# A change to a kernel

A Trainium2 kernel in raw Bass. Each change is traced through the code before it is run; then its result is given, and at the end why.

## The inputs

From the reference program:

~~~python
kernel_name = 'mk_xattn_ffn_d2_seqx_r4_6f47c1'
~~~

The reference program's inputs, by name, type and shape:

~~~text
x: float32 [16, 256, 512]
ctx_2048: float32 [16, 256, 512]
L0_xattn_Wi: float32 [1536, 16]
L0_xattn_bi: float32 [16]
L0_xattn_Wf: float32 [1536, 16]
L0_xattn_bf: float32 [16]
L0_xattn_ln_scale: float32 [512]
L0_ffn_gate_weight: float32 [32, 512]
L0_ffn_gate_up_proj: float32 [32, 384, 512]
L0_ffn_down_proj: float32 [32, 512, 192]
L0_ffn_merge_groups: int32 [32]
L0_ffn_dominant_experts: int32 [8]
L1_xattn_ssm_kernel: float32 [32, 512]
L1_xattn_D: float32 [32]
L1_ffn_gate_w: float32 [512, 7]
L1_ffn_expert_bias: float32 [7]
L1_ffn_shared_w1: float32 [1, 512, 512]
L1_ffn_shared_w2: float32 [1, 256, 512]
L1_ffn_routed_w1: float32 [7, 512, 512]
L1_ffn_routed_w2: float32 [7, 256, 512]
~~~

## The kernel

This version passes the check below. Parts that the changes do not touch are left out, as marked.

~~~python
import itertools
from contextlib import ExitStack
import concourse.bass as bass
from concourse import mybir
F32 = mybir.dt.float32
BF16 = mybir.dt.bfloat16
I32 = mybir.dt.int32
U32 = mybir.dt.uint32
F32R = mybir.dt.float32r
ALU = mybir.AluOpType
ACT = mybir.ActivationFunctionType
AX = mybir.AxisListType.X
P = 128
BANK = 512
class Queue:
    def __init__(self, engine, step):
        self.run, self.step, self.steps, self.passed = engine, step, 0, {}
    def wait_ge(self, sem, value):
        if value > self.passed.get(id(sem), 0):
            self.run.wait_ge(sem, value)
            self.passed[id(sem)] = value
    def settle(self, ins):
        ins.then_inc(self.step, 1)
        self.steps += 1
        self.wait_ge(self.step, self.steps)
class Banks:
    def __init__(self, filled, emptied):
        self.filled, self.emptied = filled, emptied
# ... lines 29 to 32 left out
    def at(self, *key):
        bank, n = self.place[key]
        return bank, self.filled[bank], self.emptied[bank], n
# ... lines 36 to 48 left out
def build_program(nc, io, shapes):
    B, S, D = shapes["x"]
    T = B * S
    KT = D // P
    NH = shapes["bi"][0]
    DH = D // NH
    NE, NG = shapes["gate_weight"][0], shapes["dominant"][0]
# ... lines 56 to 61 left out
    TOKT = T // P
    ST = S // P
# ... lines 64 to 67 left out
    VW = DH + 1
    GH = NG // 2
    JH = GH * FI // P
    PAIRS = NH // 2
# ... lines 72 to 74 left out
    with main:
        named = {}
        def signal(name):
            if name not in named:
                named[name] = main.enter_context(nc.semaphore(name))
            return named[name]
# ... lines 81 to 84 left out
        sp = Queue(nc.sync, signal("sp_step"))
        psum = main.enter_context(nc.psum_tensor("psum", [P, 8 * BANK], F32))
        bank_t = [psum[:, i * BANK:(i + 1) * BANK] for i in range(8)]
        banks = Banks([signal(f"bank{i}_filled") for i in range(8)], [signal(f"bank{i}_emptied") for i in range(8)])
# ... lines 89 to 94 left out
        def sbuf(ctx, name, shape, dt=F32):
            return ctx.enter_context(nc.sbuf_tensor(name, shape, dt))
        ident = sbuf(main, "ident", [P, P])
# ... lines 98 to 103 left out
        ident_made = signal("ident_made")
        dve.run.memset(minus_half[:, :], -0.5)
        dve.run.memset(ident[:, :], 0.0).then_inc(ident_zeroed, 1)
        pool.wait_ge(ident_zeroed, 1)
        pool.run.affine_select(out=ident[:, :], in_=ident[:, :], compare_op=ALU.not_equal,
                               fill=1.0, base=0, pattern=[[-1, P]], channel_multiplier=1).then_inc(ident_made, 1)
        pool.wait_ge(ident_made, 1)
        pe.wait_ge(ident_made, 1)
        ln_variance = signal("ln_variance")
        ln_inverse = signal("ln_inverse")
        norms = itertools.count(1)
        def norm_statistics(src, n, at=0):
# ... lines 116 to 122 left out
        def norm_inverse(n, nth, at=0):
# ... lines 124 to 130 left out
        with both:
# ... lines 132 to 217 left out
            def gate_up_high(b, half, jl):
# ... lines 219 to 223 left out
                act.run.copy(a_t[0][:, jl, :], th[jl % 2][:, :]).then_inc(act_high, 1)
            def gate_up_dve(b, half, jl):
# ... lines 226 to 231 left out
                dve.run.tensor_tensor(tj, tj, t5, ALU.mult).then_inc(emptied, 1)
                dve.wait_ge(emptied, n + 1)
            def share_dve(b, half, jl):
# ... lines 235 to 237 left out
                dve.run.scalar_tensor_tensor(tj, tj, 0.5, bank_t[bank][:, 0:S], ALU.mult, ALU.mult).then_inc(emptied, 1)
            def gate_low_dve(b, half, jl):
# ... lines 240 to 244 left out
                dve.run.tensor_tensor(a_t[1][:, jl, :], tj, a_t[0][:, jl, :].bitcast(F32), ALU.subtract).then_inc(act_low, 1)
            def down_pe(b, half, i):
# ... lines 247 to 249 left out
                for jl in range(JH):
                    pe.wait_ge(act_low, (half * B + b) * JH + jl + 1)
# ... lines 252 to 259 left out
            with one:
# ... lines 261 to 266 stand in the diff
                ln_s = sb1("ln_s", [P, D])
# ... lines 268 to 274 stand in the diff
                pick = sb1("pick", [P, 2, NI], BF16)
                zero = sb1("zero_f", [NH, S])
                XB = ST * D
                RAW = KT * 2 * FI
# ... lines 279 to 290 stand in the diff
                starts = [i * RAW for i in range(GH)] + [late_at + i * RAW for i in range(JH // PER)]
                stages2 = [spare[:, at_:at_ + RAW] for at_ in starts]
                fg = sb1("fg", [NH, S])
                ig = sb1("ig", [NH, S])
# ... lines 295 to 297 left out
                parts = sb1("parts", [GW, 3, S], BF16)
                mg = [sb1(f"mg{i}", [P, 2, S], BF16) for i in range(2)]
                h_t = sb1("h_t", [P, ST, NH, VW])
                us = sb1("us", [P, ST, NH, DH])
# ... lines 302 to 307 stand in the diff
                top = sb1("top", [P, ST, 8])
                nmx = sb1("nmx", [P, ST])
                ex = sb1("ex", [P, ST, NE])
                rep = sb1("rep", [P, ST, NE])
# ... lines 312 to 316 left out
                wr_raw = hs[:, n_if:n_if + KT * NE].rearrange("p (k n) -> p k n", k=KT)
                ht = h_t[:, :, :, :].rearrange("p t h c -> p (t h c)")
                pad, lag0, dskip = ht[0:CH, 0:P], ht[0:CH, P:P + 8], ht[0:CH, P + 8:P + 9]
                xp = [us[:, :, :, :].rearrange("p t h c -> p t (h c)"), hsq[:, :, :, :].rearrange("p t h c -> p t (h c)"), x_t[2]]
                xn3 = spare[:, 0:XB].rearrange("p (t d) -> p t d", t=ST)
                xn3_t = [spare[:, (1 + i) * XB:(2 + i) * XB].rearrange("p (k n) -> p k n", k=KT) for i in range(2)]
                stage2_loaded = [signal(f"stage2_loaded{i}") for i in range(len(stages2))]
# ... lines 324 to 329 stand in the diff
                    if b:
                        key = ("gate_up", b - 2, 1, JH - 1) if b >= 2 else ("gate_up", B - 1, 0, JH - 1)
# ... lines 332 to 336 left out
                def fetch_partial(b):
                    sp.wait_ge(x_moved[b % 4], 32 * (b // 4 + 1))
                    if b < 2:
                        sp.wait_ge(xn_ready, B)
                    elif b == 2:
                        sp.wait_ge(x_moved[2], 32 * len(range(2, B, 4)))
# ... lines 343 to 347 left out
                c_loaded = signal("c_loaded")
# ... lines 349 to 356 left out
                patterns_made = signal("patterns_made")
# ... lines 358 to 363 stand in the diff
                xn_ready = signal("xn_ready")
# ... lines 365 to 367 left out
                norm_log = signal("norm_log")
# ... lines 369 to 371 left out
                masked = signal("masked")
# ... lines 373 to 378 stand in the diff
                h_inverse = signal("h_inverse")
                xt_high = signal("xt_high")
# ... lines 381 to 407 stand in the diff
                    if b == B:
                        order.append(("fetch_weights", b))
                    for n, slot in enumerate(slots(b)):
                        for stage in slot:
                            if b == B + 1 and stage[0] == "down" and stage[2] == 0:
                                order += [("weights2", i) for i in range(GH)]
                            if 0 <= stage[1] < B:
                                order.append(stage)
                        if b < 2 and n % 2 and 3 * b + n // 2 < GH + JH // PER and n < 6:
                            order.append(("weights", 3 * b + n // 2))
# ... lines 418 to 428 stand in the diff
                    elif name == "gate_up":
                        banks.plan((name, b, 0, at[0]), 5 + (at[0] % 2 if b >= B - 2 else at[0] == 1))
                    elif name == "share":
# ... lines 432 to 436 left out
                def pair_filled(engine, n):
                    if n >= 0:
                        bank, filled, emptied, m = banks.at("weighted", n % PAIRS, n // PAIRS)
                        engine.wait_ge(filled, m + 1)
                def head_rows(h):
                    return slice(h % 4 * DH, (h % 4 + 1) * DH)
                def tensor_attention():
                    pe.wait_ge(setup_made, 1)
# ... lines 445 to 448 left out
                    def all_emptied(stage, b):
                        for t in range(ST):
                            bank, filled, emptied, n = banks.at(stage, b, t)
                            pe.wait_ge(emptied, n + 1)
                    def blocks(bank, piece):
                        a = bank[:, 0:3 * P].rearrange("p (a c) -> p a c", a=3)
                        return a[:, 0:3:2, :] if piece == 0 else a[:, 1, :]
# ... lines 456 to 464 left out
                    def decays(b, p, piece):
# ... lines 466 to 477 left out
                    for name, b, *at in order:
                        if name == "turn_query":
# ... lines 480 to 484 left out
                            for k in range(KT):
# ... lines 486 to 508 stand in the diff
                            pe.wait_ge(emptied, n)
                            pe.wait_ge(norm_log, b + 1)
# ... lines 511 to 523 left out
                        elif name == "step":
# ... lines 525 to 532 left out
                            for piece in range(2):
                                if s > 0:
                                    scores(b, s - 1, piece)
                                if s < PAIRS:
                                    decays(b, s, piece)
                        elif name == "weighted":
# ... lines 539 to 552 stand in the diff
                            bank, filled, emptied, n = banks.at(name, b, i)
                            pe.wait_ge(emptied, n)
# ... lines 555 to 591 left out
                def scalar_attention():
                    act.wait_ge(router_loaded, 64)
                    act.run.copy(w_router[0][:, :, :], wr_raw[:, :, :]).then_inc(router_high, 1)
                    pieces = dict(weight_pieces(0, stages))
                    pieces2 = dict(weight_pieces(1, stages2))
                    for name, b, *at in order:
                        if name == "weights2":
# ... lines 599 to 602 left out
                            for src, parts_ in pieces2[b]:
                                act.run.copy(parts_[0], src).then_inc(weight_high, 1)
                        elif name == "weights":
                            act.wait_ge(stage_loaded[0], loaded_by(b, 1))
                            for src, parts_ in pieces[b]:
                                act.run.copy(parts_[0], src).then_inc(weight_high, 1)
                        elif name == "turn_query":
                            t = at[0]
                            bank, filled, emptied, n = banks.at(name, b, t)
# ... lines 612 to 625 stand in the diff
                        elif name == "norms":
                            bank, filled, emptied, n = banks.at(name, b)
# ... lines 628 to 631 left out
                        elif name == "rows":
                            bank, filled, emptied, n = banks.at(name, b)
                            act.wait_ge(filled, n + 1)
                            act.wait_ge(decay_made, 2 * PAIRS * (b - 1))
                            act.run.copy(mg[b % 2][:, :, :], bank_t[bank].rearrange("p (a n) -> p a n", a=2)).then_inc(emptied, 1)
                        elif name == "step" and at[0] < PAIRS:
                            n = b * PAIRS + at[0]
                            act.wait_ge(decay_made, 2 * (n + 1))
                            pair_filled(act, n - 3)
                            act.run.activation(e_t[n % 3][:, :, :], psum[:, 0:2 * BANK].rearrange(
                                "p (j c) -> p j c", j=2)[:, :, 0:3 * P], ACT.Exp).then_inc(decay_exp, 1)
                        elif name == "weighted":
# ... lines 644 to 659 stand in the diff
                            bank, filled, emptied, n = banks.at(name, b, i)
                            act.wait_ge(filled, n + 1)
                            act.wait_ge(xt_stored, 32 * b)
                            act.run.copy(xn_t1[0][:, :, i * P:(i + 1) * P],
                                         bank_t[bank].rearrange("p (k n) -> p k n", k=KT)).then_inc(xt_high, 1)
                        elif name == "router":
                            bank, filled, emptied, n = banks.at(name, b)
                            act.wait_ge(filled, n + 1)
                            act.run.copy(lgt_s[:, :], bank_t[bank][0:NE, 0:S]).then_inc(emptied, 1)
# ... lines 669 to 681 left out
                def vector_attention():
                    def per_head(a):
                        return a[:, :, :].unsqueeze(3).broadcast_to([P, ST, NH, DH])
# ... lines 685 to 701 stand in the diff
                        for c in range(3):
                            dve.run.tensor_copy(
                                row_of[:, a, c, :].rearrange("p (r n) -> p r n", n=DH)[:, :, c * NI:(c + 1) * NI],
# ... lines 705 to 709 left out
                    for lo in (0, NH):
                        at_ = 32 if lo else 0
# ... lines 712 to 714 left out
                    ins.then_inc(setup_made, 1)
                    dve.wait_ge(router_loaded, 64)
                    dve.settle(dve.run.tensor_copy(merge_f[:, :], merge_i[:, :]))
# ... lines 718 to 724 stand in the diff
                    dve.wait_ge(ssm_loaded, 32)
                    dve.settle(dve.run.memset(pad, 0.0))
# ... lines 727 to 729 left out
                    for name, b, *at in order:
                        x = x_t[b % 4]
                        if name == "weights2":
                            dve.wait_ge(stage2_loaded[b], loaded_by(b, len(stages2)))
                            for m, (src, parts_) in enumerate(pieces2[b]):
                                dve.wait_ge(weight_high, SPLITS + splits_before(b) + m + 1)
                                dve.run.tensor_tensor(parts_[1], src, parts_[0].bitcast(F32), ALU.subtract).then_inc(weight_low, 1)
                        elif name == "weights":
                            dve.wait_ge(stage_loaded[0], loaded_by(b, 1))
                            for m, (src, parts_) in enumerate(pieces[b]):
                                dve.wait_ge(weight_high, splits_before(b) + m + 1)
                                dve.run.tensor_tensor(parts_[1], src, parts_[0].bitcast(F32), ALU.subtract).then_inc(weight_low, 1)
# ... lines 742 to 744 left out
                        elif name == "apply_x":
                            dve.wait_ge(ln_inverse, norm_no["normalise_x", b])
# ... lines 747 to 753 left out
                        elif name == "gates":
                            bank, filled, emptied, n = banks.at(name, b)
# ... lines 756 to 765 stand in the diff
                                for key in (("norms", b - 1), ("rows", b - 1)):
                                    bank, filled, emptied, n = banks.at(*key)
                                    dve.wait_ge(filled, n + 1)
                            dve.settle(dve.run.scalar_tensor_tensor(la[:, :], fg[:, :], 0.0, la[:, :], ALU.min, ALU.subtract))
                            dve.settle(dve.run.tensor_tensor_scan(fg[:, :], la[:, :], zero[:, :], 0.0, ALU.add, ALU.add))
                            dve.settle(dve.run.tensor_tensor(gm[0:NH, :], ig[:, :], fg[:, :], ALU.subtract))
                            dve.settle(dve.run.tensor_tensor_scan(gm[32:32 + NH, :], gm[0:NH, :], gm[0:NH, :], -3.0e38,
                                                                  ALU.max, ALU.max))
                            dve.run.scalar_tensor_tensor(nm[:, :], fg[:, :], -1.0, gm[32:32 + NH, :], ALU.mult,
                                                         ALU.subtract).then_inc(norm_log, 1)
                        elif name == "parts":
                            dve.wait_ge(norm_log, b + 1)
                            for c in range(3):
                                ins = dve.run.tensor_copy(parts[:, c, :], gm[:, :])
# ... lines 780 to 784 left out
                        elif name == "step" and at[0] > 0:
# ... lines 786 to 788 left out
                            c = e_t[n % 3][:, :, :]
# ... lines 790 to 796 stand in the diff
                            total = h_t[:, :, :, ones_col]
                            dve.settle(dve.run.scalar_tensor_tensor(den[:, :, :], total, -1.0, total, ALU.mult, ALU.max))
# ... lines 799 to 802 left out
                        elif name == "spread":
                            dve.wait_ge(h_squared, b + 1)
                            dve.settle(dve.run.tensor_reduce(va[:, :, :], hsq[:, :, :, :], AX, ALU.add))
                            dve.run.scalar_tensor_tensor(va[:, :, :], va[:, :, :], 1.0 / DH, den[:, :, :], ALU.mult,
                                                         ALU.add).then_inc(h_summed, 1)
# ... lines 808 to 815 left out
                        elif name == "normalise":
                            dve.wait_ge(ln_inverse, norm_no["statistics", b])
# ... lines 818 to 824 left out
                        elif name == "turn_x":
# ... lines 826 to 829 left out
                            dve.run.tensor_tensor(xn_t1[1][:, :, i * P:(i + 1) * P],
                                                  bank_t[bank].rearrange("p (k n) -> p k n", k=KT),
                                                  xn_t1[0][:, :, i * P:(i + 1) * P].bitcast(F32), ALU.subtract).then_inc(emptied, 1)
                        elif name == "logits":
# ... lines 834 to 837 left out
                            dve.run.tensor_tensor(lg[:, :, :], tv, nmx[:, :].unsqueeze(2).broadcast_to([P, ST, NE]),
                                                  ALU.subtract).then_inc(emptied, 1)
# ... lines 840 to 871 left out
                def gpsimd_attention():
# ... lines 873 to 877 left out
                    for name, b, *at in order:
                        if name == "normalise_x":
# ... lines 880 to 885 stand in the diff
                            diag = e_t[n % 3][:, :, 0:2 * P]
# ... lines 887 to 895 stand in the diff
                        elif name == "spread":
                            pool.wait_ge(h_summed, b + 1)
# ... lines 898 to 900 left out
                def sync_attention():
                    def load_batch(b):
# ... lines 903 to 907 left out
                        if b >= 2:
                            sp.wait_ge(score_made, 2 * PAIRS * (b - 1))
                        sp.run.dma_start(c_t[b % 2][:, :, :], ctr[:, :, b * S:(b + 1) * S]).then_inc(c_loaded, 16)
                    sp.run.dma_start(wif_raw[:, :, :, :], io["w_if"].rearrange("(c k p) n -> p c k n", p=P, c=3)
                                     ).then_inc(gate_w_loaded, 16)
                    sp.run.dma_start(b_if[0:NH, :], io["bi"].rearrange("(n a) -> n a", a=1)).then_inc(gate_w_loaded, 16)
                    sp.run.dma_start(b_if[32:32 + NH, :], io["bf"].rearrange("(n a) -> n a", a=1)).then_inc(gate_w_loaded, 16)
# ... lines 915 to 917 left out
                    for name, b, *at in order:
                        if name == "load":
                            load_batch(b)
                            if b == 0:
                                sp.run.dma_start(dom[:, :], io["dominant"].rearrange("(a n) -> a n", a=1)).then_inc(dom_loaded, 16)
# ... lines 923 to 927 left out
                                sp.run.dma_start(lag0, io["ssm"][:, 0:8]).then_inc(ssm_loaded, 16)
                                sp.run.dma_start(dskip, io["skip"].rearrange("(n a) -> n a", a=1)).then_inc(ssm_loaded, 16)
# ... lines 930 to 935 stand in the diff
                        elif name == "fetch_weights":
                            bank, filled, emptied, n = banks.at("weighted", PAIRS - 1, B - 1)
# ... lines 938 to 986 left out
                def tensor_second():
                    pe.wait_ge(decay_exp, B * PAIRS)
                    pe.wait_ge(scored, B * PAIRS)
# ... lines 990 to 1048 left out
                def sync_second():
# ... lines 1050 to 1065 left out
                    for i in range(4):
                        sp.wait_ge(x_moved[i], 32 * len(range(i, B, 4)))
                    for i in range(3):
                        sp.wait_ge(xp_moved[i], 32 * len(range(i, B, 3)))
                    for i in range(2):
                        sp.wait_ge(q3_stored[i], 16 * len(range(i, B, 2)))
# ... lines 1072 to 1078 left out
        rows = sbuf(late, "rows", [P, TOKT, D])
# ... lines 1080 to 1096 left out
        with cc:
# ... lines 1098 to 1160 left out
            def tensor_convolution():
                for turn in turns:
# ... lines 1163 to 1166 left out
                    elif old:
                        pe.wait_ge({"tiles": tiles_added, "turn": rows_turned, "logits": logits_read}[old[0]], old[1] + 1)
# ... lines 1169 to 1204 left out
            def scalar_convolution():
# ... lines 1206 to 1224 left out
                def normalise(r):
# ... lines 1226 to 1247 left out
            def vector_convolution():
# ... lines 1249 to 1277 left out
                def statistics(r):
# ... lines 1279 to 1421 left out
        with dd:
# ... lines 1423 to 1468 left out
            spare = sbd("spare", [P, 1])
# ... lines 1470 to 1717 left out
            def scalar_late():
# ... lines 1719 to 1729 left out
                for name, *at in order:
# ... lines 1731 to 1734 left out
                    elif name == "weights":
                        n, i = at
                        src, parts = piece_of(n, i)
# ... lines 1738 to 1786 left out
            def vector_late():
# ... lines 1788 to 1806 left out
                def low_dve(call, f, c0, w):
# ... lines 1808 to 1810 left out
                    dve.run.tensor_tensor(hidden_t[1][:, f, c0:c0 + w], pr[:, 0:w], hidden_t[0][:, f, c0:c0 + w].bitcast(F32),
                                          ALU.subtract).then_inc(hidden_low, 1)
                def decide(i):
                    bank, filled, emptied, n = banks.at("total", i)
                    dve.wait_ge(filled, n + 1)
                    dve.run.tensor_scalar(refused[:, :], bank_t[bank][0:Q, 0:1], float(CAP) - 0.5, float(1 << BITS[i]),
                                          ALU.is_lt, ALU.mult).then_inc(emptied, 1)
# ... lines 1818 to 1821 left out
                for name, *at in order:
                    if name == "weights":
                        n, i = at
                        src, parts = piece_of(n, i)
                        dve.wait_ge(expert_loaded, 32 * (n + 1))
                        dve.wait_ge(expert_high, n * PIECES + i + 1)
                        dve.run.tensor_tensor(parts[1], src, parts[0].bitcast(F32), ALU.subtract).then_inc(expert_low, 1)
# ... lines 1829 to 1915 left out
                    elif name == "hot":
# ... lines 1917 to 1926 left out
                        dve.run.tensor_tensor(hot_lo[c % 2][:, :, :], slot_b[:, 0, n].unsqueeze(2).broadcast_to(shape),
                                              col_lo[:, :].unsqueeze(1).broadcast_to(shape), ALU.is_equal).then_inc(hot_made, 1)
# ... lines 1929 to 1957 left out
                    elif name == "slot_turn":
# ... lines 1959 to 1963 left out
                        dve.run.tensor_tensor(xts[e % 2][1][:, :, i * P:i * P + n],
                                              bank_t[bank].rearrange("p (k n) -> p k n", k=KT)[:, :, 0:n],
                                              xts[e % 2][0][:, :, i * P:i * P + n].bitcast(F32), ALU.subtract).then_inc(emptied, 1)
# ... lines 1967 to 1970 left out
                    elif name == "routed":
# ... lines 1972 to 1978 left out
                        dve.run.tensor_scalar(yg[i][0:n, :], bank_t[bank][0:n, :], xg[e % SETS * NT + i][0:n, D + e:D + e + 1], None,
                                              ALU.mult).then_inc(emptied, 1)
            def gpsimd_late():
# ... lines 1982 to 1997 left out
                pool.run.iota(spare[:, :], pattern=[[0, 1]], base=T, channel_multiplier=1, **exact).then_inc(route_patterns, 1)
# ... lines 1999 to 2033 left out
            def sync_late():
# ... lines 2035 to 2040 left out
                for name, *at in order:
                    if name == "weights" and at[1] == PIECES - 1 and at[0] + 1 <= ER:
                        load_expert(at[0] + 1)
                    elif name == "split" and at[0] % BLK == BLK - 1:
# ... lines 2045 to 2049 left out
                        sp.run.dma_start(rows[:, blk * BLK:(blk + 1) * BLK, :], x3b[blk]).then_inc(x3_loaded[blk % 2], 16)
# ... lines 2051 to 2055 left out
                    elif name == "out_add" and at[1] == BLK - 1:
# ... lines 2057 to 2060 left out
                        sp.run.dma_start(outb[blk], rows[:, blk * BLK:(blk + 1) * BLK, :]).then_inc(out_stored[blk // EARLY], 16)
# ... lines 2062 to 2072 left out
def kernel(**inputs):
# ... lines 2074 to 2077 left out
    B, S, D = a["x"].shape
    T = B * S
    NH = a["L0_xattn_bi"].shape[0]
    ctx = a["ctx_2048"].reshape(T, D)
    ctx_t = np.ascontiguousarray(ctx.T)
    CH = a["L1_xattn_ssm_kernel"].shape[0]
# ... lines 2084 to 2090 stand in the diff
        "gate_weight_t": np.ascontiguousarray(a["L0_ffn_gate_weight"].T),
        "gate_up_t": np.ascontiguousarray(a["L0_ffn_gate_up_proj"].transpose(0, 2, 1)),
# ... lines 2093 to 2101 left out
    io = {k: nc.dram_tensor("in_" + k, list(v.shape), mybir.dt.from_np(v.dtype), kind="ExternalInput").ap()
          for k, v in arrays.items()}
    io["out"] = nc.dram_tensor("out_x", [T + 128, D], F32, kind="ExternalOutput").ap()
# ... lines 2105 to 2110 left out
~~~

## The check

Each version is built for the chip and then run in the instruction-level simulator with its race detector on. The run must end, and the outputs must be finite and agree with the reference within bounds. A version can fail by a data race, a semaphore race, a deadlock, NaN or inf, wrong values, a read of memory that it has not written, or a refusal by the build. The simulator fills memory that was never written with NaN and refuses most reads of bytes that still belong to an earlier tile.

## Change 1, to the kernel above

~~~diff
--- before.py
+++ after.py
@@ -261,6 +261,7 @@
                 def sb1(name, shape, dt=F32):
                     return sbuf(one, name, shape, dt)
                 GW = 32 + NH
+                GROUP = 64
                 NI = NH // 4
                 w_if = sb1("w_if", [P, 2, KT, GW])
                 b_if = sb1("b_if", [GW, 1])
@@ -268,7 +269,6 @@
                 w_router = [sb1(f"w_router_{c}", [P, KT, NE], F32R) for c in "hl"]
                 merge_i = sb1("merge_i", [3 * NE, 1], I32)
                 merge_f = sb1("merge_f", [3 * NE, 1])
-                centring = sb1("centring", [P, P])
                 row_of = sb1("row_of", [GW, 2, 3, P], BF16)
                 head_sum = sb1("head_sum", [NH, NI])
                 head_in = sb1("head_in", [NH, NI], BF16)
@@ -279,12 +279,13 @@
                 x_all = sb1("x_all", [P, 3 * XB + RAW])
                 x_t = [x_all[:, i * XB:(i + 1) * XB].rearrange("p (t d) -> p t d", t=ST) for i in range(4)]
                 stages = [x_all[:, 3 * XB:3 * XB + RAW]]
-                CB, VB, EB = KT * S, ST * NH * VW, 2 * 3 * P
+                CB, VB, EB = KT * S, ST * NH * VW + GROUP - VW + 1, 2 * 3 * P
                 spare = sb1("operands", [P, 4 * CB + 2 * VB + 3 * EB + XB])
                 c_t = [spare[:, i * CB:(i + 1) * CB].rearrange("p (k n) -> p k n", k=KT) for i in range(2)]
                 q_t = [spare[:, (2 + i) * CB:(3 + i) * CB].rearrange("p (k n) -> p k n", k=KT) for i in range(2)]
-                v_tok = [spare[:, 4 * CB + i * VB:4 * CB + (i + 1) * VB].rearrange("p (t h c) -> p t h c", t=ST, h=NH)
-                         for i in range(2)]
+                v_flat = [spare[:, 4 * CB + i * VB:4 * CB + (i + 1) * VB] for i in range(2)]
+                v_tok = [a[:, 0:ST * NH * VW].rearrange("p (t h c) -> p t h c", t=ST, h=NH) for a in v_flat]
+                h_rows = sb1("h_rows", [P, S])
                 late_at = 4 * CB + 2 * VB
                 e_t = [spare[:, late_at + i * EB:late_at + (i + 1) * EB].rearrange("p (j c) -> p j c", j=2) for i in range(3)]
                 xq = spare[:, late_at + 3 * EB:late_at + 3 * EB + XB].rearrange("p (t d) -> p t d", t=ST)
@@ -302,6 +303,7 @@
                 hsq = sb1("hsq", [P, ST, NH, DH])
                 den = sb1("den", [P, ST, NH])
                 va = sb1("va", [P, ST, NH])
+                vm = sb1("vm", [P, ST, NH])
                 en_tok = [sb1(f"en_tok{i}", [P, ST, NH]) for i in range(2)]
                 lgt_s = sb1("lgt_s", [NE, S])
                 lg = sb1("lg", [P, ST, NE])
@@ -324,6 +326,9 @@
                 xt_loaded = [signal(f"xt_loaded{i}") for i in range(2)]
                 xp_moved = [signal(f"xp{i}_loaded_then_stored") for i in range(3)]
                 xr = io["x"].rearrange("(b t p) d -> b p t d", p=P, t=ST)
+                vr = io["ctx"].rearrange("(b t p) (h c) -> b p t h c", p=P, t=ST, h=NH)
+                def raw_values(b):
+                    return hsq if b else us
                 ctr = io["ctx_t"].rearrange("(k p) n -> p k n", p=P)
                 def fetch_turned(b):
                     sp.wait_ge(xt_stored, 32 * (b + 1))
@@ -358,6 +363,7 @@
                 group_ready = signal("group_ready")
                 router_high = signal("router_high")
                 setup_made = signal("setup_made")
+                router_split = signal("router_split")
                 pick_summed = signal("pick_summed")
                 pick_ready = signal("pick_ready")
                 xq_ready = signal("xq_ready")
@@ -373,6 +379,9 @@
                 score_made = signal("score_made")
                 scored = signal("scored")
                 den_ready = signal("den_ready")
+                values_loaded = signal("values_loaded")
+                values_summed = signal("values_summed")
+                values_ready = signal("values_ready")
                 h_squared = signal("h_squared")
                 h_scaled = signal("h_scaled")
                 h_summed = signal("h_summed")
@@ -381,27 +390,28 @@
                 logits_exp = signal("logits_exp")
                 shares_ready = signal("shares_ready")
                 def operands(b):
-                    return [("load", b), ("normalise_x", b), ("apply_x", b), ("turn_query", b, 0), ("turn_query", b, 1),
-                            ("values", b, 0), ("gates", b), ("values", b, 1), ("decays", b), ("parts", b), ("norms", b),
+                    return [("load", b), ("load_values", b), ("normalise_x", b), ("apply_x", b), ("turn_query", b, 0),
+                            ("turn_query", b, 1), ("gates", b), ("gates_log", b), ("sum_values", b), ("values", b), ("decays", b), ("parts", b), ("norms", b),
                             ("rows", b)]
                 def slots(b):
                     a, e, f, o = b, b - 1, b - 2, b + 1
-                    yield [("step", a, 0), ("sums", e), ("gate_up", f, 0), ("turn_shares", f), ("load", o)]
+                    yield [("step", a, 0), ("turn_h", e, 7), ("sums", e), ("gate_up", f, 0), ("turn_shares", f), ("load", o)]
                     yield [("step", a, 1), ("share", f, 0), ("spread", e), ("gate_low", f, 0), ("gate_up", f, 1),
-                           ("share", f, 1)]
-                    yield [("step", a, 2), ("weighted", a, 0), ("normalise_x", o), ("gate_low", f, 1), ("gate_up", f, 2),
-                           ("share", f, 2)]
-                    yield [("step", a, 3), ("weighted", a, 1), ("apply_x", o), ("residual", e), ("gate_low", f, 2),
-                           ("gate_up", f, 3), ("share", f, 3)]
-                    yield [("step", a, 4), ("weighted", a, 2), ("statistics", e), ("turn_query", o, 0), ("gate_low", f, 3),
-                           ("gate_up", f, 4), ("share", f, 4), ("turn_query", o, 1)]
-                    yield [("step", a, 5), ("weighted", a, 3), ("normalise", e), ("values", o, 0), ("gate_low", f, 4),
-                           ("gate_up", f, 5), ("share", f, 5)]
-                    yield [("step", a, 6), ("weighted", a, 4), ("turn_x", e, 0), ("turn_x", e, 1), ("gates", o)]
-                    yield [("step", a, 7), ("weighted", a, 5), ("gate_low", f, 5), ("values", o, 1), ("router", e),
-                           ("decays", o), ("down", f, 0), ("parts", o)]
-                    yield [("step", a, 8), ("norms", o), ("weighted", a, 6), ("logits", e), ("down", f, 1),
-                           ("store_x2", f), ("rows", o), ("shares", e)]
+                           ("share", f, 1), ("normalise_x", o)]
+                    yield [("step", a, 2), ("weighted", a, 0), ("load_values", o), ("gate_low", f, 1), ("gate_up", f, 2),
+                           ("share", f, 2), ("turn_h", a, 0), ("apply_x", o)]
+                    yield [("step", a, 3), ("weighted", a, 1), ("residual", e), ("gate_low", f, 2), ("gate_up", f, 3),
+                           ("share", f, 3), ("turn_h", a, 1), ("turn_query", o, 0)]
+                    yield [("step", a, 4), ("weighted", a, 2), ("turn_query", o, 1), ("statistics", e), ("gate_low", f, 3),
+                           ("gate_up", f, 4), ("share", f, 4), ("turn_h", a, 2)]
+                    yield [("step", a, 5), ("weighted", a, 3), ("normalise", e), ("gates", o), ("gate_low", f, 4),
+                           ("gate_up", f, 5), ("share", f, 5), ("turn_h", a, 3), ("gates_log", o)]
+                    yield [("step", a, 6), ("weighted", a, 4), ("turn_x", e, 0), ("turn_x", e, 1), ("sum_values", o),
+                           ("decays", o), ("turn_h", a, 4)]
+                    yield [("step", a, 7), ("weighted", a, 5), ("gate_low", f, 5), ("values", o), ("router", e), ("parts", o),
+                           ("down", f, 0), ("turn_h", a, 5), ("norms", o)]
+                    yield [("step", a, 8), ("weighted", a, 6), ("logits", e), ("down", f, 1), ("store_x2", f),
+                           ("turn_h", a, 6), ("rows", o), ("shares", e)]
                     yield [("weighted", a, 7)]
                 order = operands(0)
                 for b in range(B + 2):
@@ -418,11 +428,11 @@
                 order += [("weights2", GH + i) for i in range(JH // PER)]
                 norm_no = {}
                 for name, b, *at in order:
-                    if name in ("turn_query", "values", "turn_x"):
+                    if name in ("turn_query", "turn_x"):
                         banks.plan((name, b, at[0]), (7, 5)[at[0]] if name == "turn_x" else 6)
                     elif name in ("gates", "norms", "rows"):
                         banks.plan((name, b), 6)
-                    elif name == "weighted":
+                    elif name in ("weighted", "turn_h"):
                         banks.plan((name, *at, b), 4)
                     elif name in ("router", "logits", "turn_shares"):
                         banks.plan((name, b), 7)
@@ -486,23 +496,17 @@
                                 ins = pe.run.transpose(bank_t[bank][:, k * P:(k + 1) * P], xq[:, t, k * P:(k + 1) * P],
                                                        ident[:, :])
                             ins.then_inc(filled, 1)
-                        elif name == "values":
-                            t = at[0]
-                            bank, filled, emptied, n = banks.at(name, b, t)
-                            pe.wait_ge(emptied, n)
-                            pe.wait_ge(c_loaded, 16 * (b + 1))
-                            for k in range(KT):
-                                ins = pe.run.matmul(bank_t[bank][:, k * P:(k + 1) * P], c_t[b % 2][:, k, t * P:(t + 1) * P],
-                                                    centring[:, :], start=True, stop=True)
-                            ins.then_inc(filled, 1)
                         elif name == "gates":
                             bank, filled, emptied, n = banks.at(name, b)
                             pe.wait_ge(emptied, n)
                             all_emptied("turn_query", b)
+                            pe.wait_ge(c_loaded, 16 * (b + 1))
                             for k in range(2 * KT):
                                 src = q_t[b % 2] if k < KT else c_t[b % 2]
-                                ins = pe.run.matmul(bank_t[bank][0:GW, 0:S], w_if[:, k // KT, k % KT, :], src[:, k % KT, :],
-                                                    start=(k == 0), stop=(k == 2 * KT - 1))
+                                at_ = k % 2 * GROUP
+                                ins = pe.run.matmul(bank_t[bank][at_:at_ + GW, 0:S], w_if[:, k // KT, k % KT, :],
+                                                    src[:, k % KT, :], start=(k < 2), stop=(k >= 2 * KT - 2),
+                                                    tile_position=(0, at_))
                             ins.then_inc(filled, 1)
                         elif name == "norms":
                             bank, filled, emptied, n = banks.at(name, b)
@@ -539,14 +543,25 @@
                             p = at[0]
                             bank, filled, emptied, n = banks.at(name, p, b)
                             pe.wait_ge(emptied, n)
-                            all_emptied("values", b)
+                            pe.wait_ge(values_ready, b + 1)
                             pe.wait_ge(scored, b * PAIRS + p + 1)
-                            hv = bank_t[bank][:, 0:ST * 2 * VW].rearrange("p (t h c) -> p t h c", t=ST, h=2)
                             c = e_t[(b * PAIRS + p) % 3]
-                            for j in range(2):
-                                for st, blk, tt in ((0, 0, 0), (1, 2, 0), (1, 1, 1)):
-                                    ins = pe.run.matmul(hv[:, st, j, :], c[:, j, blk * P:(blk + 1) * P],
-                                                        v_tok[b % 2][:, tt, 2 * p + j, :], start=(blk != 1), stop=(blk != 2))
+                            for tt in range(ST):
+                                for j in range(2):
+                                    at_ = (tt * NH + 2 * p + j) * VW
+                                    rows_ = blocks(c[:, j, :], tt)
+                                    ins = pe.run.matmul(bank_t[bank][j * GROUP:(j + 1) * GROUP, tt * P:S],
+                                                        v_flat[b % 2][:, at_:at_ + GROUP], rows_,
+                                                        start=(tt == 0), stop=(tt == ST - 1), tile_position=(0, j * GROUP))
+                            ins.then_inc(filled, 1)
+                        elif name == "turn_h":
+                            bank, filled, emptied, n = banks.at("weighted", at[0], b)
+                            pe.wait_ge(emptied, n + 1)
+                            bank, filled, emptied, n = banks.at(name, at[0], b)
+                            pe.wait_ge(emptied, n)
+                            for t in range(ST):
+                                ins = pe.run.transpose(bank_t[bank][:, t * P:(t + 1) * P], h_rows[:, t * P:(t + 1) * P],
+                                                       ident[:, :])
                             ins.then_inc(filled, 1)
                         elif name == "turn_x":
                             i = at[0]
@@ -612,14 +627,7 @@
                             act.wait_ge(filled, n + 1)
                             act.run.copy(q_t[b % 2][:, :, t * P:(t + 1) * P],
                                          bank_t[bank].rearrange("p (k n) -> p k n", k=KT)).then_inc(emptied, 1)
-                        elif name == "values":
-                            t = at[0]
-                            bank, filled, emptied, n = banks.at(name, b, t)
-                            act.wait_ge(filled, n + 1)
-                            pair_filled(act, (b - 1) * PAIRS - 1)
-                            act.run.copy(v_tok[b % 2][:, t, :, 0:DH], bank_t[bank].rearrange("p (h c) -> p h c", c=DH)
-                                         ).then_inc(emptied, 1)
-                        elif name == "gates":
+                        elif name == "gates_log":
                             act.wait_ge(decay_abs, b + 1)
                             act.settle(act.run.activation(la[:, :], la[:, :], ACT.Exp, scale=-1.0))
                             act.run.activation(la[:, :], la[:, :], ACT.Ln, bias=1.0).then_inc(decay_log, 1)
@@ -644,16 +652,22 @@
                             p = at[0]
                             bank, filled, emptied, n = banks.at(name, p, b)
                             act.wait_ge(filled, n + 1)
+                            act.run.copy(h_rows[:, :], bank_t[bank][:, 0:S]).then_inc(emptied, 1)
+                        elif name == "turn_h":
+                            p = at[0]
+                            bank, filled, emptied, n = banks.at(name, p, b)
+                            act.wait_ge(filled, n + 1)
                             act.wait_ge(kpad_stored, 32)
                             act.wait_ge(h_scaled, b)
                             act.wait_ge(den_ready, b)
                             act.run.copy(h_t[:, :, 2 * p:2 * p + 2, :],
-                                         bank_t[bank][:, 0:ST * 2 * VW].rearrange("p (t h c) -> p t h c", t=ST, h=2)
+                                         bank_t[bank][:, 0:S].rearrange("p (t h c) -> p t h c", t=ST, h=2)[:, :, :, 0:VW]
                                          ).then_inc(emptied, 1)
                         elif name == "sums":
-                            bank, filled, emptied, n = banks.at("weighted", PAIRS - 1, b)
+                            bank, filled, emptied, n = banks.at("turn_h", PAIRS - 1, b)
                             act.wait_ge(emptied, n + 1)
                             act.wait_ge(h_summed, b)
+                            act.wait_ge(values_ready, min(b + 2, B))
                             act.run.activation(hsq[:, :, :, :], h_t[:, :, :, 0:DH], ACT.Square).then_inc(h_squared, 1)
                         elif name == "turn_x":
                             i = at[0]
@@ -685,17 +699,12 @@
                     dve.run.memset(zero[:, :], 0.0)
                     dve.run.memset(gm[:, :], 0.0)
                     dve.run.memset(row_of[:, :, :, :], 0.0)
-                    dve.run.memset(centring[:, :], 0.0)
-                    for v in v_tok:
+                    for v, flat in zip(v_tok, v_flat):
                         dve.run.memset(v[:, :, :, DH:VW], 1.0)
+                        dve.run.memset(flat[:, ST * NH * VW:VB], 0.0)
                     dve.run.memset(w_if[:, :, :, :], 0.0)
                     dve.run.memset(ident_b[:, :], 0.0).then_inc(setup_zeroed, 1)
                     dve.wait_ge(setup_zeroed, 1)
-                    for i in range(P // DH):
-                        ins = dve.run.memset(centring[i * DH:(i + 1) * DH, i * DH:(i + 1) * DH], -1.0 / DH)
-                    dve.settle(ins)
-                    dve.wait_ge(ident_made, 1)
-                    dve.run.tensor_tensor(centring[:, :], centring[:, :], ident[:, :], ALU.add)
                     dve.wait_ge(patterns_made, 2)
                     for a in range(2):
                         lo = 32 if a == 0 else 0
@@ -718,7 +727,8 @@
                     dve.run.tensor_scalar(of_group[:, :, :], of_group[:, :, :], merge_f[:, 0:1], None,
                                           ALU.is_equal).then_inc(group_ready, 1)
                     dve.wait_ge(router_high, 1)
-                    dve.run.tensor_tensor(w_router[1][:, :, :], wr_raw[:, :, :], w_router[0][:, :, :].bitcast(F32), ALU.subtract)
+                    dve.run.tensor_tensor(w_router[1][:, :, :], wr_raw[:, :, :], w_router[0][:, :, :].bitcast(F32), ALU.subtract
+                                          ).then_inc(router_split, 1)
                     dve.wait_ge(pick_summed, 1)
                     dve.run.tensor_copy(pick[:, 0, :], bank_t[7][:, 0:NI])
                     dve.run.tensor_scalar(pick[:, 1, :], bank_t[7][:, 0:NI], -1.0, None, ALU.mult).then_inc(pick_ready, 1)
@@ -756,10 +766,17 @@
                             tb = bank_t[bank]
                             dve.wait_ge(filled, n + 1)
                             dve.run.tensor_scalar(fg[:, :], tb[32:32 + NH, 0:S], b_if[32:32 + NH, 0:1], None, ALU.add)
-                            dve.run.tensor_scalar(ig[:, :], tb[0:NH, 0:S], b_if[0:NH, 0:1], None, ALU.add).then_inc(emptied, 1)
+                            dve.settle(dve.run.tensor_scalar(ig[:, :], tb[0:NH, 0:S], b_if[0:NH, 0:1], None, ALU.add))
+                            dve.run.tensor_tensor(fg[:, :], fg[:, :], tb[GROUP + 32:GROUP + GW, 0:S], ALU.add)
+                            dve.run.tensor_tensor(ig[:, :], ig[:, :], tb[GROUP:GROUP + NH, 0:S], ALU.add).then_inc(emptied, 1)
                             dve.wait_ge(emptied, n + 1)
                             dve.run.scalar_tensor_tensor(la[:, :], fg[:, :], -1.0, fg[:, :], ALU.mult, ALU.max
                                                          ).then_inc(decay_abs, 1)
+                        elif name == "sum_values":
+                            dve.wait_ge(values_loaded, 16 * (b + 1))
+                            dve.wait_ge(values_ready, b)
+                            dve.settle(dve.run.tensor_reduce(vm[:, :, :], raw_values(b)[:, :, :, :], AX, ALU.add))
+                            dve.run.tensor_scalar(vm[:, :, :], vm[:, :, :], 1.0 / DH, None, ALU.mult).then_inc(values_summed, 1)
                         elif name == "decays":
                             dve.wait_ge(decay_log, b + 1)
                             if b:
@@ -790,7 +807,7 @@
                             dve.run.scalar_tensor_tensor(c, psum[:, 2 * BANK:4 * BANK].rearrange("p (j c) -> p j c", j=2)[
                                 :, :, 0:3 * P], float(DH) ** -0.5, c, ALU.mult, ALU.mult).then_inc(scored, 1)
                         elif name == "sums":
-                            bank, filled, emptied, n = banks.at("weighted", PAIRS - 1, b)
+                            bank, filled, emptied, n = banks.at("turn_h", PAIRS - 1, b)
                             dve.wait_ge(emptied, n + 1)
                             bank, filled, emptied, n = banks.at("norms", b)
                             dve.wait_ge(emptied, n + 1)
@@ -880,6 +897,12 @@
                             norm_inverse(ST, norm_no[name, b])
                         elif name == "statistics":
                             norm_inverse(ST, norm_no[name, b], ST)
+                        elif name == "values":
+                            pool.wait_ge(values_summed, b + 1)
+                            pair_filled(pool, (b - 1) * PAIRS - 1)
+                            pool.run.tensor_tensor(v_tok[b % 2][:, :, :, 0:DH], raw_values(b)[:, :, :, :],
+                                                   vm[:, :, :].unsqueeze(3).broadcast_to([P, ST, NH, DH]), ALU.subtract
+                                                   ).then_inc(values_ready, 1)
                         elif name == "step" and at[0] < PAIRS:
                             n = b * PAIRS + at[0]
                             pool.wait_ge(decay_exp, n + 1)
@@ -887,9 +910,10 @@
                             pool.run.affine_select(out=diag, in_=diag, compare_op=ALU.is_ge, fill=0.0, base=0,
                                                    pattern=[[0, 2], [0, 2], [1, P]], channel_multiplier=-1).then_inc(masked, 1)
                         elif name == "sums":
-                            bank, filled, emptied, n = banks.at("weighted", PAIRS - 1, b)
+                            bank, filled, emptied, n = banks.at("turn_h", PAIRS - 1, b)
                             pool.wait_ge(emptied, n + 1)
                             pool.wait_ge(gate_w_loaded, 64)
+                            pool.wait_ge(values_ready, 1)
                             pool.run.tensor_tensor(us[:, :, :, :], h_t[:, :, :, 0:DH],
                                                    ln_s[:, :].rearrange("p (h c) -> p h c", c=DH).unsqueeze(1).broadcast_to(
                                                        [P, ST, NH, DH]), ALU.mult).then_inc(h_scaled, 1)
@@ -930,6 +954,15 @@
                                 sp.wait_ge(ssm_padded, 1)
                                 sp.run.dma_start(kpad_d[:, P:P - 1 + L], io["ssm"][:, 1:L]).then_inc(kpad_stored, 16)
                                 sp.run.dma_start(kpad_d[:, 0:P], pad).then_inc(kpad_stored, 16)
+                        elif name == "load_values":
+                            if b == 1:
+                                sp.wait_ge(setup_made, 1)
+                                sp.wait_ge(router_split, 1)
+                            elif b:
+                                sp.wait_ge(h_summed, b - 1)
+                            if b:
+                                sp.wait_ge(values_ready, b)
+                            sp.run.dma_start(raw_values(b)[:, :, :, :], vr[b]).then_inc(values_loaded, 16)
                         elif name == "weights":
                             sp.wait_ge(weight_low, splits_before(b))
                             load_weights(0, b, stages, stage_loaded)
@@ -2084,7 +2117,7 @@
     pairs = ctx_t.reshape(D // 128, 128, 2, B // 2, CH // 2, 2, S // CH)[:, ::-1].transpose(2, 4, 1, 5, 0, 3, 6)
     arrays = {
         "x": a["x"].reshape(T, D),
-        "ctx_t": ctx_t,
+        "ctx": ctx, "ctx_t": ctx_t,
         "ctx_pairs": np.concatenate([pairs, pairs[..., 0:4]], axis=-1).reshape(CH, 128, -1),
         "w_if": np.concatenate([a["L0_xattn_Wi"], a["L0_xattn_Wf"]], axis=1),
         "bi": a["L0_xattn_bi"], "bf": a["L0_xattn_bf"], "ln_scale": a["L0_xattn_ln_scale"],
~~~

### Trace

1. Hunks in order.
 - Constants: `GROUP = 64` is added and `centring` is dropped.
 - `VB` gains `GROUP - VW + 1`; `v_flat`, `h_rows` and `vm` are new.
 - `vr` is a view of the new input `ctx`; `raw_values(b)` is `us` for b = 0, else `hsq`.
 - New semaphores: `router_split`, `values_loaded`, `values_summed`, `values_ready`.
 - Schedule: "values" loses its t index and moves to the Pool; "load_values", "sum_values", "gates_log" and "turn_h" are new; several stages move. `turn_h` is planned in bank 4, and values leave bank 6.
 - PE: gates split into column groups at 0 and 64; "weighted" yields channel rows; "turn_h" transposes them.
 - ACT: `h_rows` copy, `h_t` copy from turn_h, extra wait in sums.
 - DVE: centring set-up removed, tail memset, two adds in gates, sum_values.
 - Pool: the subtraction into `v_tok`, plus waits. SP: load_values. Host: `ctx` array.

2. Shapes. Slots run step 0..8, so PAIRS = 8 and NH = 16. `head_rows` places 4 heads in 128 partitions, so DH = 32, VW = 33, D = 512, KT = 4. The input x is [16, 256, 512], so S = 256, ST = 2, and the view of `bank_t[bank][:, 0:S]` as t, h=2, c pairs with GROUP = 64. GW = 48.

3. Does the 64-column stationary read stay in its buffer? VB = 1056 + 32 = 1088. The last start is (16 + 15)*33 = 1023, ending at 1087. Bytes 1056..1087 are cleared by `flat[:, ST * NH * VW:VB]`. For lower heads the extra 31 columns are the next head's data, and tt = 0, head 15 runs into tt = 1, head 0; the Pool writes both t in one instruction, and the ones column is set up. All of it is finite.

4. Weighted arithmetic. tt = 0 takes blocks 0 and 2 to columns 0:256 (st 0 and st 1); tt = 1 takes block 1 to columns 128:256 with start false. The old list was (0,0,0), (1,2,0), (1,1,1), the same products. Operands are swapped, so rows become channels. j = 0 starts quadrants 0 and 1, j = 1 starts 2 and 3; the Trainium skill's PSUM page says `first_mm` clears the whole bank only on the quadrants written, so neither start clears the other's bits. Columns 0:128 never see stop; that page gives `last_mm` no observable effect. Output start partitions 0 and 64 match `tile_position`.

5. Gates. k even goes to partitions 0..47, k odd to 64..111; starts at k = 0, 1, stops at k = 6, 7. DVE adds `tb[96:112]` to fg and `tb[64:80]` to ig, one PSUM input each, after a settle. Bias enters once. `c_loaded` is now awaited by gates itself, replacing the wait lost with values.

6. Bank 4 and `h_rows`. The order is weighted 0, turn_h 0, weighted 1, ..., weighted 7 in slot 9, turn_h(e,7) in the next slot 0. PE turn_h waits for weighted's `emptied` n+1, the ACT copy into `h_rows`. Could ACT overwrite `h_rows` under the transposes? Weighted p+1 waits until turn_h p is emptied, which ACT does only after `filled`; no overwrite is possible. The last one, turn_h(B-1,7), falls in iteration B with stage[1] < B, so it is kept. The transpose puts j*64+c at column t*128+j*64+c, as the `h_t` view reads.

7. `h_t`. Turn_h ACT keeps the waits `h_scaled`, `den_ready`, `kpad_stored`; the ACT Square of b-1 is earlier on ACT than the `h_rows` copy whose `emptied` PE awaits before turn_h's transposes, and ACT awaits their `filled`. Sums on ACT, DVE and Pool wait on turn_h 7. No reader was left on the old key, except SP's fetch_weights, which concerns operands in `spare` and for which weighted is the right key.

8. `hsq` as staging. Load_values(2) waits `h_summed` >= 1 (spread 0 has read hsq) and `values_ready` >= 2 (values 1 consumed). It sits in iteration 1 slot 2, spread 0 in slot 1. ACT's Square for sums(1), iteration 2 slot 0, waits `values_ready` >= 3, made by values(2) in iteration 1 slot 7. Sums(0) waits 2. At the end min(b+2, B) caps it. No cycle, and no overlap of DMA and Square. One load is in flight on `values_loaded` at a time, since the next waits `values_ready`.

9. `us`, batch 0. Pool sums waits `values_ready` >= 1, needed because the Q7 cores are not ordered with each other. Is `us` free during set-up? The placement of `hs` and `of_group` is in lines left out; load_values(1) into `hsq` waits for `setup_made` and `router_split`, which fits `hs` lying in `hsq`. This stays an unseen placement.

10. `vm` and `v_tok`. Sum_values(b) waits `values_ready` >= b before rewriting vm; reduce is settled before the scale by 1/32. Pool subtracts the mean, equal to the old centring product. `pair_filled(pool, (b-1)*8-1)`: b = 2 gives pair 7 of batch 0, the last reader of v_tok[0]. PE waits `values_ready` b+1.

11. Removed DVE waits. `ident_made` and a settle vanish. `row_of` and `w_if` memsets are still covered by `setup_zeroed`. A hidden read of `ident` on DVE would be ordered through `patterns_made`, as the Pool waits `ident_made` first.

12. Moved stages. Gates(o) in slot 5, gates_log(o) ends slot 5, decays in slot 6 waits `decay_log` and norms/rows(b-1) filled; norms(o) in slot 7 follows. la, fg, ig are DVE-written, ACT touching la only between `decay_abs` and `decay_log`. Turn_query(o) in slots 3 and 4 writes q_t[o%2], whose scores of a-1 precede the PE transposes. Apply_x(o) rewrites xq after step(a,1), later than turn_query(a) on PE. The normalise_x and statistics numbering comes from the same `order`.

13. Deadlock probe. Iteration 0: SP load_values(1) needs values(0), in operands(0); DVE sum_values(1), slot 6, needs that DMA; Pool values(1), slot 7; nothing before them waits for anything later. Iteration 1: SP load(2) needs score_made 16, given in iteration 0 step 8. ACT Exp at step s needs weighted s-3, issued in slot s-1. A middle trip repeats this.

14. Space: -512 + 1024 + 256 + 128 = +896 bytes per partition; the total cannot be formed from the page. With JH = 6, GH*RAW = 8*768 = 6144, still below the new `late_at` 6208.

15. Weighing. No fault is met in the printed lines. The riskiest new access is the DMA of raw values into `hsq` beside ACT's Square; `act.wait_ge(values_ready, min(b + 2, B))` with `sp.wait_ge(h_summed, b - 1)` closes it. Remaining doubt rests on set-up scratch possibly in `us`, hidden uses of `hsq` in residual, and space. A pass is forecast.

Verdict before the run: it passes the check (chance of passing: 76 in 100).

### Result

The version failed with a data race.

~~~text
RaceCondition: Serialization hazard (Vector (DVE) instruction with SBUF inputs in different quadrants then Vector (DVE) read through the second SBUF read interface): the earlier instruction is DVE instruction #225 and engine DVE is only synchronized with DVE instructions through #224 when the current instruction issues; the earlier instruction's two SBUF tensor inputs start in different quadrants (groups of 32 partitions), the current one has two SBUF tensor inputs or may run in a two-port perf mode (trn2: and reads a quadrant of the earlier one's second input), and the engine does not wait until it is empty before any instruction after the earlier one, the current one included: it can hang.
Earlier instruction:
I-9409 : DVE TensorScalarPtr wait:S[dve_step]>=79 out=[dt.float32@nm_set:[[256, 16], [1, 256]]] in=[dt.float32@fg_set:[[256, 16], [1, 256]], -1, dt.float32@gm_set+8192:[[256, 16], [1, 256]]] op0=AluOpType.mult reverse0=False op1=AluOpType.subtract reverse1=False apply_transpose=False is_tensor_scalar_addr=False is_scalar_tensor_tensor=True is_tensor_tensor_scan=False negate_second_output=False  update:S[norm_log]++1
Current instruction:
I-9415 : DVE TensorTensor wait:S[ffn_act_high]>=6 out=[dt.float32r@a_t_l_set+1280:[[1536, 128], [1, 256]]] in=[dt.float32@th1_set:[[256, 128], [1, 256]], dt.float32@a_t_h_set+1280:[[1536, 128], [1, 256]]] op=AluOpType.subtract  update:S[ffn_act_low]++1
~~~

## Trying a fix

The earlier instruction I-9409 is the `nm` write of "decays": `fg` starts in quadrant 0 and `gm[32:32 + NH, :]`, at offset 8192 with rows of 256, in quadrant 1. It increments `norm_log`. The current I-9415 is the subtraction of `gate_low_dve`, reading `th` and `a_t[0]` over 128 partitions, quadrant 1 included. DVE is synchronized only through #224, while the earlier one is #225. Before the change "decays" followed "gate_low" in slot 7, and the next wait on `norm_log` was in "parts". The change moved ("decays", o) to slot 6, ahead of ("gate_low", f, 5), but left "parts" in slot 7 behind it. A DVE wait must come between. Placed directly behind the `nm` write, it holds for every schedule; no other printed attention-loop DVE instruction mixes quadrants in two SBUF inputs.

~~~diff
--- before.py
+++ after.py
@@ -791,4 +791,5 @@
                             dve.run.scalar_tensor_tensor(nm[:, :], fg[:, :], -1.0, gm[32:32 + NH, :], ALU.mult,
                                                          ALU.subtract).then_inc(norm_log, 1)
+                            dve.wait_ge(norm_log, b + 1)
                         elif name == "parts":
                             dve.wait_ge(norm_log, b + 1)
~~~

`norm_log` rises once per batch, at this instruction, so `b + 1` is exact and depends on nothing later; no deadlock or space cost arises. The later wait in "parts" is skipped by `Queue.wait_ge`, yet program order on DVE keeps it covered. `ffn_act_high` >= 6 points to batch 0 of the feed-forward, so steady-state stages had been reached. A fault in the last batches or in left-out scratch uses could still show. Chance of passing: 87 in 100.

The patched version passed the check.

The run confirms that the wait removes the exposure and that no further fault shows in the check; the patched version was not run on a chip. The patch cures the fault and gives up only the overlap of the `nm` write with the next DVE stage. "A DVE wait must come between" is too strong: a DRAIN or a held instruction would serve, as would, by the printed stages, `("decays", o)` behind `("gate_low", f, 5)`, at the cost of the new order; that version was not run.

## Why change 1 failed

The deciding rule is in the Trainium skill's VectorE page and in the message. After an instruction with two SBUF tensor inputs that start in different quadrants, a wait on it, a DRAIN or a held instruction (which may be the reader itself) must come before the next reader through the second SBUF interface that shares the quadrant of its second input. Before the change, slot 7 listed only `("down", f, 0)` between "decays" and "parts". By that page a trn2 chip can hang too; no chip run is shown.

The trace in hindsight. Step 12 went wrong. It noted "decays in slot 6" and "norms(o) in slot 7 follows", but checked only data dependencies, never the DVE neighbours of the moved stage. The change put two DVE stages, step 7 and gate_low 5, between "decays" and "parts". The mixed start partitions in "decays", the two slot lists and gate_low's two SBUF inputs showed this risk before the run. Lines of both stages are left out (786 to 788 and 240 to 244), so it is the message that settles that no wait on the `nm` write and no held instruction stood between. Step 15 therefore had no ground for "No fault is met".

Step 14 kept the old `late_at`: 4 * 1024 + 2 * 1088 is 6272, not 6208. Its conclusion about 6144 survives. Step 3 called 1056..1087 bytes; they are float32 elements. Step 9's reason for the wait on `values_ready` in the Pool's sums does not hold either: values(0) and sums(0) both cover all 128 partitions from partition 0, so each Q7 core meets only its own 16 partitions. Step 7 named fetch_weights as the only reader left on the "weighted" key, but `pair_filled` still uses that key too, rightly, since it guards the operands that weighted reads. None of these slips bears on the failure.

To carry over. When a change reorders stages on the Vector engine, find each instruction whose two SBUF tensor inputs start in different quadrants. Then check that a wait on its completion, a DRAIN or a held instruction (which may be the reader itself) still comes before the next reader through the second SBUF interface that shares the quadrant of its second input.
